# A change to a kernel

A Trainium2 kernel in Tile for eight cores. Each change is traced through the code before it is run; then its result is given, and at the end why.

## The inputs

From the reference program:

~~~python
kernel_name = 'mk_flamingo_gated_d1_seqx_r8_662c69'
~~~

The reference program's inputs, by name, type and shape, before any split over the cores:

~~~text
x: bfloat16 [16, 128, 256]
ctx_2048: bfloat16 [16, 128, 256]
g_xattn: bfloat16 [1]
g_ffn: bfloat16 [1]
L0_xattn_Wq: bfloat16 [256, 256]
L0_xattn_bq: bfloat16 [256]
L0_xattn_Wkv: bfloat16 [256, 512]
L0_xattn_bkv: bfloat16 [512]
L0_xattn_Wp: bfloat16 [256, 256]
L0_xattn_bp: bfloat16 [256]
L0_ffn_router_w: bfloat16 [32, 256]
L0_ffn_expert_bias: bfloat16 [32]
L0_ffn_gate_w: bfloat16 [32, 128, 256]
L0_ffn_up_w: bfloat16 [32, 128, 256]
L0_ffn_down_w: bfloat16 [32, 256, 128]
L0_ffn_shared_gate_w: bfloat16 [128, 256]
L0_ffn_shared_up_w: bfloat16 [128, 256]
L0_ffn_shared_down_w: bfloat16 [256, 128]
~~~

## The kernel

This version passes the check below.

~~~python
import math
import concourse.bass as bass
from concourse import mybir
from concourse.masks import make_identity
F32 = mybir.dt.float32
F16 = mybir.dt.float16
BF = mybir.dt.bfloat16
AF = mybir.ActivationFunctionType
ALU = mybir.AluOpType
AX = mybir.AxisListType
ALLC = ("core_a", "core_b", "hbm")
MAGIC = 12582912.0
LN255 = math.log(255.0)
LN255_HI = 5.5390625
GROUPS = [list(range(8))]
def input_shard_spec():
    return {
        "x": (ALLC, None, None),
        "ctx_2048": (ALLC, None, None),
        "L0_ffn_gate_w": (ALLC, None, None),
        "L0_ffn_up_w": (ALLC, None, None),
        "L0_ffn_down_w": (ALLC, None, None),
    }
def kernel(tc, ins, outs):
    nc = tc.nc
    V, S, G, T = nc.vector, nc.scalar, nc.gpsimd, nc.tensor
    out = outs[0]
    ins = {k: v[:] for k, v in ins.items()}
    with tc.sbuf_pool(name="cst", bufs=1) as cst, tc.sbuf_pool(name="wk", bufs=1) as wk:
        ms = tc.manual_schedule()
        ms.__enter__()
        pk_cm = tc.sbuf_pool(name="pk", bufs=1)
        pk = pk_cm.__enter__()
        ctx_sb = pk.tile([128, 2, 256], BF, name="ctx_sb")
        x_sb = cst.tile([128, 2, 256], BF, name="x_sb")
        wq = pk.tile([128, 2, 256], BF, name="wq")
        wkv = pk.tile([128, 2, 512], BF, name="wkv")
        wp = cst.tile([128, 4, 256], BF, name="wp")
        brow = cst.tile([1, 1024], BF, name="brow")
        gg = cst.tile([128, 2], BF, name="gg")
        rw = cst.tile([32, 256], BF, name="rw")
        eb = cst.tile([1, 32], BF, name="eb")
        wge = pk.tile([128, 5, 256], BF, name="wge")
        wue = pk.tile([128, 5, 256], BF, name="wue")
        wde = pk.tile([128, 5, 2, 128], BF, name="wde")
        nc.sync.dma_start(out=ctx_sb[:], in_=ins["ctx_2048"].rearrange("t p c -> p t c"))
        nc.scalar.dma_start(out=wkv[:], in_=ins["L0_xattn_Wkv"].rearrange("(k p) n -> p k n", p=128))
        nc.sync.dma_start(out=brow[0:1, 0:512], in_=ins["L0_xattn_bkv"][None, :])
        nc.scalar.dma_start(out=x_sb[:], in_=ins["x"].rearrange("t p c -> p t c"))
        nc.sync.dma_start(out=brow[0:1, 512:768], in_=ins["L0_xattn_bq"][None, :])
        nc.sync.dma_start(out=wq[:], in_=ins["L0_xattn_Wq"].rearrange("(k p) n -> p k n", p=128))
        nc.sync.dma_start(out=gg[:, 0:1], in_=ins["g_xattn"][None, :].to_broadcast([128, 1]))
        nc.sync.dma_start(out=gg[:, 1:2], in_=ins["g_ffn"][None, :].to_broadcast([128, 1]))
        nc.sync.dma_start(out=wge[:, 0:4, :], in_=ins["L0_ffn_gate_w"].rearrange("e i d -> i e d"))
        nc.sync.dma_start(out=wue[:, 0:4, :], in_=ins["L0_ffn_up_w"].rearrange("e i d -> i e d"))
        for e in range(4):
            nc.sync.dma_start(out=wde[:, e, :, :], in_=ins["L0_ffn_down_w"][e].rearrange("(b p) i -> p b i", p=128))
        nc.sync.dma_start(out=wge[:, 4, :], in_=ins["L0_ffn_shared_gate_w"])
        nc.sync.dma_start(out=wue[:, 4, :], in_=ins["L0_ffn_shared_up_w"])
        nc.sync.dma_start(out=wde[:, 4, :, :], in_=ins["L0_ffn_shared_down_w"].rearrange("(b p) i -> p b i", p=128))
        nc.sync.dma_start(out=rw[:], in_=ins["L0_ffn_router_w"])
        nc.sync.dma_start(out=eb[:], in_=ins["L0_ffn_expert_bias"][None, :])
        nc.sync.dma_start(out=brow[0:1, 768:1024], in_=ins["L0_xattn_bp"][None, :])
        idb = cst.tile([128, 128], BF, name="idb")
        idh = cst.tile([128, 128], F16, name="idh")
        make_identity(nc, idb[:])
        ones_b = cst.tile([128, 128], BF, name="ones_b")
        V.memset(ones_b[:], 1.0)
        ones_r = cst.tile([1, 256], BF, name="ones_r")
        V.memset(ones_r[:], 1.0)
        ones_f = cst.tile([128, 32], F32, name="ones_f")
        V.memset(ones_f[:], 1.0)
        neg1024 = cst.tile([128, 1], F16, name="neg1024")
        V.memset(neg1024[:], -1024.0)
        eps5 = cst.tile([128, 1], F32, name="eps5")
        V.memset(eps5[:], 1e-5)
        kstA = pk.tile([128, 2, 16, 32], F16, name="kstA")
        kstB = pk.tile([128, 2, 16, 32], F16, name="kstB")
        qst1 = pk.tile([128, 2, 16, 32], F16, name="qst1")
        qstA = pk.tile([128, 2, 16, 32], F16, name="qstA")
        qstB = cst.tile([128, 2, 16, 32], F16, name="qstB")
        wvp = pk.tile([128, 2, 16, 32], BF, name="wvp")
        bvp = pk.tile([1, 16, 32], BF, name="bvp")
        V.memset(kstB[:], 0.0)
        V.memset(kstB[:, :, :, 16:20], 1.0)
        G.memset(bvp[:], 0.0)
        G.memset(wvp[:], 0.0)
        V.memset(wp[:], 0.0)
        for j in range(4):
            nc.sync.dma_start(
                out=wp[32 * j : 32 * j + 16, :, :],
                in_=ins["L0_xattn_Wp"].rearrange("(g j d) n -> j d g n", g=4, j=4)[j],
            )
        ctxT = pk.tile([128, 2, 256], BF, name="ctxT")
        xT = pk.tile([128, 2, 256], BF, name="xT")
        vT = pk.tile([128, 4, 256], F32, name="vT")
        vd = pk.tile([128, 4, 256], F16, name="vd")
        vmine = cst.tile([128, 512], F16, name="vmine")
        vall = cst.tile([128, 8 * 512 + 16], F16, name="vall")
        vm1 = cst.tile([128, 4], F32, name="vm1")
        vm8 = cst.tile([128, 8, 4], F32, name="vm8")
        kmine = [cst.tile([128, 512], F16, name=f"kmine{g}") for g in range(4)]
        kall = [cst.tile([128, 8, 512], F16, name=f"kall{g}") for g in range(4)]
        qT1 = cst.tile([128, 4, 256], F16, name="qT1")
        qTA = cst.tile([128, 4, 256], F16, name="qTA")
        wmine = cst.tile([128, 4 * 768], BF, name="wmine")
        wsh = cst.tile([128, 768], BF, name="wsh")
        wall = cst.tile([128, 8, 4 * 768], BF, name="wall")
        rwT = cst.tile([128, 2, 32], BF, name="rwT")
        wsum = pk.tile([128, 512], F32, name="wsum")
        atH = cst.tile([128, 4, 256], F16, name="atH")
        atL = cst.tile([128, 4, 256], F16, name="atL")
        lsv = cst.tile([128, 4], F32, name="lsv")
        scq = cst.tile([128, 32], F32, name="scq")
        V.memset(vall[:, 4096:4112], 0.0)
        stats = wk.tile([128, 2, 6], F32, name="stats")
        mv = wk.tile([128, 2, 2], F32, name="mv")
        lnv = wk.tile([128, 2], F32, name="lnv")
        rstd = wk.tile([128, 2], F32, name="rstd")
        nmean = wk.tile([128, 2], F32, name="nmean")
        nmr = wk.tile([128, 2], F32, name="nmr")
        cvl = wk.tile([128, 4], F32, name="cvl")
        cv8 = wk.tile([128, 8, 4], F32, name="cv8")
        nmagic = wk.tile([128, 1], F32, name="nmagic")
        tg = cst.tile([128, 2], F32, name="tg")
        vmx = wk.tile([128, 4], F32, name="vmx")
        vrs = wk.tile([128, 4], F32, name="vrs")
        magic = wk.tile([128, 1], F32, name="magic")
        y_sb = [cst.tile([128, 256], BF, name=f"y_sb{t}") for t in range(2)]
        y_all = [cst.tile([128, 8, 256], BF, name=f"y_all{t}") for t in range(2)]
        x2 = [cst.tile([128, 256], F32, name=f"x2_{t}") for t in range(2)]
        hT = [cst.tile([128, 2, 128], F16, name=f"hT{t}") for t in range(2)]
        ebb = cst.tile([128, 32], F32, name="ebb")
        mhalf = cst.tile([128, 1], F32, name="mhalf")
        pbc = [cst.tile([128, 32, 128], F16, name=f"pbc{t}") for t in range(2)]
        pdr = [tc.dram_tile([32, 128], F16, name=f"pdr{t}") for t in range(2)]
        coll = tc.collective(
            replica_groups=GROUPS,
            shared_outs=[vm8[:], cv8[:], vall[:, 0:4096], wall[:]] + [k_[:] for k_ in kall] + [y_[:] for y_ in y_all],
            sems=10,
        )
        cc = coll.__enter__()
        def th(t):
            return t.rearrange("p t h d -> p (t h) d")
        def bc16(sc):
            return sc.unsqueeze(2).to_broadcast([128, 32, 16])
        pa_cm = tc.psum_pool(name="pa", bufs=1)
        pa = pa_cm.__enter__()
        def bank(shape, dtype):
            return pa.tile(shape, dtype, name="st", bufs=4)
        def s1_bank(shape, dtype):
            return pa.tile(shape, dtype, name="s1", bufs=3)
        S.preload_act_table_set("natural_log_exp_and_others")
        pt = bank([128, 2, 256], BF)
        for k in range(2):
            for t in range(2):
                T.transpose(pt[:, k, t * 128 : t * 128 + 128], ctx_sb[:, t, k * 128 : k * 128 + 128], idb[:])
        V.tensor_copy(ctxT[:], pt[:])
        psk = bank([128, 2, 256], F32)
        for t in range(2):
            for k in range(2):
                T.matmul(psk[:, t, :], ctxT[:, k, t * 128 : t * 128 + 128], wkv[:, k, 0:256], start=(k == 0), stop=False)
            T.matmul(psk[:, t, :], ones_r[0:1, 0:128], brow[0:1, 0:256], start=False, stop=True)
        V.tensor_copy(idh[:], idb[:])
        for t in range(2):
            V.bn_stats(stats[:, t, :], x_sb[:, t, :])
            V.bn_aggr(mv[:, t, :], stats[:, t, :])
        V.tensor_scalar(nmean[:], mv[:, :, 0], -1.0, None, op0=ALU.mult)
        S.activation(lnv[:], mv[:, :, 1], AF.Ln, bias=eps5[:], scale=1.0)
        S.activation(rstd[:], lnv[:], AF.Exp, scale=-0.5)
        ptx = bank([128, 2, 256], BF)
        for k in range(2):
            for t in range(2):
                T.transpose(ptx[:, k, t * 128 : t * 128 + 128], x_sb[:, t, k * 128 : k * 128 + 128], idb[:])
        S.copy(xT[:], ptx[:])
        psw = bank([128, 512], F32)
        for k in range(2):
            T.matmul(psw[:, 0:256], ones_b[:], wq[:, k, :], start=(k == 0), stop=(k == 1))
        T.matmul(psw[:, 256:512], ones_r[0:1, 0:128], brow[0:1, 512:768], start=True, stop=True)
        S.copy(wsum[:], psw[:])
        qc = pk.tile([128, 2, 256], F32, name="qc")
        G.tensor_tensor(nmr[:], nmean[:], rstd[:], op=ALU.mult)
        for t in range(2):
            G.tensor_scalar(qc[:, t, :], wsum[:, 0:256], nmr[:, t : t + 1], 0.0, op0=ALU.mult, op1=ALU.add)
        G.tensor_tensor(qc[:], qc[:], wsum[:, 256:512].unsqueeze(1).to_broadcast([128, 2, 256]), op=ALU.add)
        psq = bank([128, 2, 256], F32)
        for t in range(2):
            for k in range(2):
                T.matmul(psq[:, t, :], xT[:, k, t * 128 : t * 128 + 128], wq[:, k, :], start=(k == 0), stop=(k == 1))
        def quant_rows(src, tag):
            am = pk.tile([128, 32], F32, name="am" + tag)
            sc = pk.tile([128, 32], F32, name="sc" + tag)
            rs = pk.tile([128, 32], F32, name="rs" + tag)
            t1 = pk.tile([128, 32, 16], F32, name="t1" + tag)
            s3 = src.rearrange("p t (h d) -> p (t h) d", d=16)
            V.tensor_reduce(am[:], s3, op=ALU.max, axis=AX.X, apply_absolute_value=True)
            V.tensor_scalar(sc[:], am[:], 1.0 / 127.0, 1e-8, op0=ALU.mult, op1=ALU.max)
            V.reciprocal(rs[:], sc[:])
            V.tensor_tensor(t1[:], s3, bc16(rs[:]), op=ALU.mult)
            V.tensor_scalar(t1[:], t1[:], MAGIC, MAGIC, op0=ALU.add, op1=ALU.subtract)
            return t1, sc
        t1k, sck = quant_rows(psk[:], "k")
        kd = pk.tile([128, 32, 16], F32, name="kd")
        V.tensor_tensor(kd[:], t1k[:], bc16(sck[:]), op=ALU.mult)
        S.copy(th(kstA[:])[:, :, 0:16], kd[:])
        G.tensor_copy(th(kstB[:])[:, :, 0:16], kd[:])
        qf = pk.tile([128, 2, 256], F32, name="qf")
        for t in range(2):
            V.scalar_tensor_tensor(qf[:, t, :], psq[:, t, :], rstd[:, t : t + 1], qc[:, t, :], op0=ALU.mult, op1=ALU.add)
        V.tensor_tensor(th(kstA[:])[:, :, 16:32], kd[:], th(kstA[:])[:, :, 0:16], op=ALU.subtract)
        G.tensor_copy(wvp[:, :, :, 0:16], wkv[:, :, 256:512].rearrange("p k (h d) -> p k h d", d=16))
        G.tensor_copy(bvp[0:1, :, 0:16], brow[0:1, 256:512].rearrange("p (h d) -> p h d", d=16))
        G.memset(qstB[:], 0.0)
        G.memset(qstB[:, :, :, 18], LN255_HI)
        G.memset(qstB[:, :, :, 19], LN255 - LN255_HI)
        G.memset(magic[:], MAGIC)
        G.memset(nmagic[:], -MAGIC)
        def k_piece(g):
            ptk = s1_bank([128, 512], F16)
            for i, st in enumerate((kstA, kstB)):
                for t in range(2):
                    T.transpose(
                        ptk[:, i * 256 + t * 128 : i * 256 + t * 128 + 128],
                        st[:, t, 4 * g : 4 * g + 4, :].rearrange("p h d -> p (h d)"),
                        idh[:],
                    )
            S.copy(kmine[g][:], ptk[:])
            cc.remote_dma_broadcast_einops(kall[g][:], kmine[g][:], remote_sem=cc.sems[1 + g], repeat="R p f -> S p R f")
        k_piece(0)
        psv = [bank([128, 2, 256], F32) for _ in range(2)]
        for g in range(4):
            wv = [wvp[:, k, 4 * g : 4 * g + 4, :].rearrange("p h d -> p (h d)") for k in range(2)]
            for k in range(2):
                T.matmul(psv[g // 2][:, g % 2, :], wv[k], ctxT[:, k, :], start=(k == 0), stop=False)
            T.matmul(
                psv[g // 2][:, g % 2, :],
                bvp[0:1, 4 * g : 4 * g + 4, :].rearrange("p h d -> p (h d)"),
                ones_r[0:1, :],
                start=False,
                stop=True,
            )
        t1q, sq_ = quant_rows(qf[:], "q")
        S.copy(th(qst1[:])[:, :, 0:16], t1q[:])
        V.tensor_copy(th(qst1[:])[:, :, 16:32], t1q[:])
        V.tensor_scalar(scq[:], sq_[:], 0.25, None, op0=ALU.mult)
        for j in range(2):
            V.tensor_reduce(vm1[:, 2 * j : 2 * j + 2], psv[j][:], op=ALU.max, axis=AX.X, apply_absolute_value=True)
        cc.remote_dma_broadcast_einops(vm8[:], vm1[:], remote_sem=cc.sems[0], repeat="R p f -> S p R f")
        qd = pk.tile([128, 32, 16], F32, name="qd")
        for g in range(1, 4):
            k_piece(g)
        def q_transposes(st, dst):
            ptq = bank([128, 4, 256], F16)
            for g in range(4):
                for t in range(2):
                    T.transpose(
                        ptq[:, g, t * 128 : t * 128 + 128],
                        st[:, t, 4 * g : 4 * g + 4, :].rearrange("p h d -> p (h d)"),
                        idh[:],
                    )
                if g == 0:
                    S.copy(dst[:, 0, :], ptq[:, 0, :])
            S.copy(dst[:, 1:4, :], ptq[:, 1:4, :])
        q_transposes(qst1, qT1)
        for j in range(2):
            S.copy(vT[:, 2 * j : 2 * j + 2, :], psv[j][:])
        def q_rest1():
            G.tensor_tensor(qd[:], t1q[:], bc16(scq[:]), op=ALU.mult)
            for h_ in range(2):
                S.copy(th(qstA[:])[:, :, 16 * h_ : 16 * h_ + 16], qd[:])
            G.tensor_tensor(th(qstB[:])[:, :, 0:16], qd[:], th(qstA[:])[:, :, 0:16], op=ALU.subtract)
        def q_rest2():
            q_transposes(qstA, qTA)
        def v_scale():
            cc.wait_inc(cc.sems[0], 16, acquire=[vm8[:]])
            V.tensor_reduce(vmx[:], vm8[:].rearrange("p r c -> p c r"), op=ALU.max, axis=AX.X)
            V.tensor_scalar(vmx[:], vmx[:], 1.0 / 127.0, 1e-8, op0=ALU.mult, op1=ALU.max)
            V.reciprocal(vrs[:], vmx[:])
            for g in range(4):
                G.tensor_scalar(vT[:, g, :], vT[:, g, :], vrs[:, g : g + 1], MAGIC, op0=ALU.mult, op1=ALU.add)
            for g in range(4):
                S.activation(vd[:, g, :], vT[:, g, :], AF.Identity, bias=nmagic[:], accum_out=cvl[:, g : g + 1])
            S.activation(lsv[:], vmx[:], AF.Ln)
        def v_send():
            ptv = bank([128, 2, 4, 4, 32], F16)
            for t in range(2):
                for g in range(4):
                    T.transpose(ptv[:, t, g].rearrange("p h d -> p (h d)"), vd[:, g, t * 128 : t * 128 + 128], idh[:])
            S.copy(
                vmine[:].rearrange("p (a d) -> p a d", d=16), ptv[:].rearrange("p t g h d -> p (t g h) d")[:, :, 0:16]
            )
            cc.remote_dma_broadcast_einops(
                vall[:, 0:4096].rearrange("p (r f) -> p r f", r=8), vmine[:], remote_sem=cc.sems[5], repeat="R p f -> S p R f"
            )
            cc.remote_dma_broadcast_einops(cv8[:], cvl[:], remote_sem=cc.sems[9], repeat="R p f -> S p R f")
        def w_prep(e):
            pw = bank([128, 768], BF)
            for b in range(2):
                T.transpose(pw[:, b * 128 : b * 128 + 128], wge[:, e, b * 128 : b * 128 + 128], idb[:])
                T.transpose(pw[:, 256 + b * 128 : 384 + b * 128], wue[:, e, b * 128 : b * 128 + 128], idb[:])
                T.transpose(pw[:, 512 + b * 128 : 640 + b * 128], wde[:, e, b, :], idb[:])
            dst = wmine[:, e * 768 : e * 768 + 768] if e < 4 else wsh[:]
            S.copy(dst, pw[:])
        def w_send():
            cc.remote_dma_broadcast_einops(wall[:], wmine[:], remote_sem=cc.sems[6], repeat="R p f -> S p R f")
            prw = bank([128, 2, 32], BF)
            for k in range(2):
                T.transpose(prw[:, k, :], rw[:, k * 128 : k * 128 + 128], idb[0:32, 0:32])
            S.copy(rwT[:], prw[:])
        def gates1():
            G.tensor_scalar(tg[:], gg[:], -2.0, 80.0, op0=ALU.mult, op1=ALU.min)
            S.activation(tg[:], tg[:], AF.Exp)
            G.tensor_scalar(tg[:], tg[:], 1.0, 1.0, op0=ALU.mult, op1=ALU.add)
        def gates2():
            V.reciprocal(tg[:], tg[:])
            G.tensor_scalar(tg[:], tg[:], 2.0, -1.0, op0=ALU.mult, op1=ALU.add)
        cv = wk.tile([128, 4], F32, name="cv")
        qms, reds, accs, ers = {}, {}, {}, {}
        blocks = [(t, g) for t in range(2) for g in range(4)]
        units = [(t, g, qu, hl) for t, g in blocks for qu in range(4) for hl in range(4)]
        def s1_mm(u):
            t, g, qu, hl = units[u]
            rows = slice(32 * hl, 32 * hl + 32)
            ps = s1_bank([128, 512], F32)
            T.matmul(
                ps[:],
                qT1[rows, g, t * 128 : t * 128 + 128],
                kall[g][rows, 2 * qu : 2 * qu + 2, 0:256],
                start=True,
                stop=True,
                tile_position=(32 * hl, 0),
            )
            return ps
        def s1_red(u, ps):
            t, g, qu, hl = units[u]
            if u % 16 == 0:
                reds[t, g] = wk.tile([128, 4, 4], F32, name="red", bufs=2)
            V.tensor_reduce(reds[t, g][:, hl, qu : qu + 1], ps[:], op=ALU.max, axis=AX.X)
            if u % 16 == 15:
                nm = wk.tile([128, 4], F32, name="nm", bufs=2)
                V.tensor_reduce(nm[:], reds[t, g][:], op=ALU.max, axis=AX.X, negate=True)
                hs = slice(4 * g, 4 * g + 4)
                G.tensor_tensor(nm[:], nm[:], scq[:, t * 16 + 4 * g : t * 16 + 4 * g + 4], op=ALU.mult)
                G.tensor_copy(qstB[:, t, hs, 16], nm[:])
                G.tensor_tensor(qstB[:, t, hs, 17], nm[:], qstB[:, t, hs, 16], op=ALU.subtract)
                pend.append((t, g))
        pend = []
        def qm_flush():
            while pend:
                t, g = pend.pop(0)
                qms[t, g] = wk.tile([128, 128], F16, name="qm", bufs=3)
                ptm = bank([128, 128], F16)
                T.transpose(ptm[:], qstB[:, t, 4 * g : 4 * g + 4, :].rearrange("p h d -> p (h d)"), idh[:])
                S.copy(qms[t, g][:], ptm[:])
        def cv_fin():
            cc.wait_inc(cc.sems[9], 16, acquire=[cv8[:]])
            V.tensor_reduce(cv[:], cv8[:].rearrange("p r c -> p c r"), op=ALU.add, axis=AX.X)
            V.tensor_scalar(cv[:], cv[:], -1024.0, None, op0=ALU.mult)
        later, act_q = [], []
        acc = pa.tile([128, 256], F32, name="acc")
        def pv(t, g, q4, part):
            e, r = ers[t, g, q4]
            for kk in (2 * part, 2 * part + 1):
                kt = q4 * 4 + kk
                for hl in range(4):
                    v0 = kt * 256 + 16 * (4 * g + hl)
                    T.matmul(
                        acc[32 * hl : 32 * hl + 32, 0:128],
                        vall[:, v0 : v0 + 32],
                        r[:, hl, kk * 128 : kk * 128 + 128],
                        start=(kt == 0),
                        stop=(kt == 15),
                        tile_position=(0, 32 * hl),
                        skip_group_check=True,
                    )
            for kk in (2 * part, 2 * part + 1):
                kt = q4 * 4 + kk
                for hl in range(4):
                    T.matmul(
                        acc[32 * hl : 32 * hl + 32, 128:256],
                        ones_f[:],
                        e[:, hl, kk * 128 : kk * 128 + 128],
                        start=False,
                        stop=(kt == 15),
                        tile_position=(0, 32 * hl),
                        skip_group_check=True,
                    )
            if q4 == 3 and part == 1:
                ls = ab.tile([128, 128], F32, name="ls", bufs=2)
                rc = ab.tile([128, 128], F32, name="rc", bufs=2)
                ov = ab.tile([128, 128], F32, name="ov", bufs=2)
                tq = slice(t * 128, t * 128 + 128)
                asb = ab.tile([128, 256], F32, name="asb", bufs=2)
                S.copy(asb[:], acc[:])
                act_q.append(lambda: S.activation(ls[:], asb[:, 128:256], AF.Ln))
                act_q.append(lambda: S.activation(ov[:], asb[:, 0:128], AF.Identity, bias=cv[:, g : g + 1]))
                def last():
                    S.activation(rc[:], ls[:], AF.Exp, scale=-1.0, bias=lsv[:, g : g + 1])
                    later.append(lambda: G.tensor_tensor(ov[:], ov[:], rc[:], op=ALU.mult))
                    later.append(lambda: G.tensor_copy(atH[:, g, tq], ov[:]))
                    later.append(lambda: G.tensor_tensor(atL[:, g, tq], ov[:], atH[:, g, tq], op=ALU.subtract))
                act_q.append(last)
        def mid_hops(t, mbank):
            P = {}
            if t == 0:
                G.memset(mhalf[:], -0.5)
            tq = slice(t * 128, t * 128 + 128)
            def wtile(shape, dtype, name):
                P[name] = wk.tile(shape, dtype, name=name + str(t))
                return P[name]
            def h0():
                pso = mbank([128, 256], F32)
                P["pso"] = pso
                for g in range(4):
                    T.matmul(pso[:], atH[:, g, tq], wp[:, g, :], start=(g == 0), stop=False)
                    T.matmul(pso[:], atL[:, g, tq], wp[:, g, :], start=False, stop=False)
                T.matmul(pso[:], ones_r[0:1, 0:128], brow[0:1, 768:1024], start=False, stop=True)
                if t == 0:
                    pbe = mbank([128, 32], F32)
                    T.matmul(pbe[:], ones_r[0:1, 0:128], eb[:], start=True, stop=True)
                    V.tensor_copy(ebb[:], pbe[:])
            def h1():
                st2 = wtile([128, 6], F32, "st2")
                mv2 = wtile([128, 2], F32, "mv2")
                rs2 = wtile([128, 1], F32, "rs2")
                hf = wtile([128, 256], F32, "hf")
                hh = wtile([128, 256], F16, "hh")
                hl_ = wtile([128, 256], F16, "hl_")
                V.scalar_tensor_tensor(x2[t][:], P["pso"][:], tg[:, 0:1], x_sb[:, t, :], op0=ALU.mult, op1=ALU.add)
                V.bn_stats(st2[:], x2[t][:])
                V.bn_aggr(mv2[:], st2[:])
                V.tensor_scalar(rs2[:], mv2[:, 1:2], 1e-5, None, op0=ALU.add)
                G.tensor_tensor(rs2[:], rs2[:], mhalf[:], op=ALU.pow)
            def h1b():
                rs2, mv2, hf, hh, hl_ = (P[n_] for n_ in ("rs2", "mv2", "hf", "hh", "hl_"))
                V.tensor_scalar(hf[:], x2[t][:], mv2[:, 0:1], rs2[:], op0=ALU.subtract, op1=ALU.mult)
                V.tensor_copy(hh[:], hf[:])
                V.tensor_tensor(hl_[:], hf[:], hh[:], op=ALU.subtract)
            def h2():
                ph = mbank([128, 2, 2, 128], F16)
                hTl = wtile([128, 2, 128], F16, "hTl")
                for j, src in enumerate((P["hh"], P["hl_"])):
                    for k in range(2):
                        T.transpose(ph[:, j, k, :], src[:, k * 128 : k * 128 + 128], idh[:])
                S.copy(hT[t][:], ph[:, 0])
                S.copy(hTl[:], ph[:, 1])
            def h3():
                psl = mbank([128, 32], F32)
                P["psl"] = psl
                for j, src in enumerate((hT[t], P["hTl"])):
                    for k in range(2):
                        T.matmul(psl[:], src[:, k, :], rwT[:, k, :], start=(j == 0 and k == 0), stop=(j == 1 and k == 1))
            def h4():
                ab_ = wtile([128, 32], F32, "ab_")
                ey = wtile([128, 32], F32, "ey")
                S.activation(ab_[:], P["psl"][:], AF.Abs)
                S.activation(ey[:], ab_[:], AF.Exp, scale=-1.0)
            def h5():
                w1 = wtile([128, 32], F32, "w1")
                w2 = wtile([128, 32], F32, "w2")
                sp = wtile([128, 32], F32, "sp")
                V.tensor_scalar(w1[:], P["ey"][:], 1.0, None, op0=ALU.add)
                V.scalar_tensor_tensor(w2[:], w1[:], 1.0, P["ey"][:], op0=ALU.subtract, op1=ALU.subtract)
                V.scalar_tensor_tensor(w2[:], P["psl"][:], 0.0, w2[:], op0=ALU.max, op1=ALU.subtract)
                S.activation(sp[:], w1[:], AF.Ln)
            def h6():
                sp, w2 = P["sp"], P["w2"]
                sco = wtile([128, 32], F32, "sco")
                V.tensor_tensor(sp[:], sp[:], w2[:], op=ALU.add)
                V.tensor_scalar(sp[:], sp[:], 1e-37, None, op0=ALU.max)
                S.activation(sp[:], sp[:], AF.Ln)
                S.activation(sco[:], sp[:], AF.Exp, scale=0.5)
                if t == 1:
                    S.preload_act_table_set("silu_and_others")
            def h6b():
                sco = P["sco"]
                sel_s = wtile([128, 32], F32, "sel_s")
                top = wtile([128, 8], F32, "top")
                pr = wtile([128, 32], F32, "pr")
                ssum = wtile([128, 1], F32, "ssum")
                srec = wtile([128, 1], F32, "srec")
                prh = wtile([128, 32], F16, "prh")
                V.tensor_tensor(sel_s[:], sco[:], ebb[:], op=ALU.add)
                V.max(top[:], sel_s[:])
                V.scalar_tensor_tensor(pr[:], sel_s[:], top[:, 3:4], sco[:], op0=ALU.is_ge, op1=ALU.mult, accum_out=ssum[:])
                V.tensor_scalar(ssum[:], ssum[:], 1e-20, None, op0=ALU.add)
                V.reciprocal(srec[:], ssum[:])
                V.tensor_scalar(prh[:], pr[:], srec[:], None, op0=ALU.mult)
            def h7():
                ppt = mbank([32, 128], F16)
                pT = wtile([32, 128], F16, "pT")
                T.transpose(ppt[:], P["prh"][:], idh[:])
                V.tensor_copy(pT[:], ppt[:])
                nc.sync.dma_start(out=pdr[t][:, :], in_=pT[:])
                nc.sync.dma_start(
                    out=pbc[t][:].rearrange("p e k -> p (e k)"),
                    in_=pdr[t][:, :].rearrange("e k -> (e k)")[None, :].to_broadcast([128, 32 * 128]),
                )
            return [h0, h1, h1b, h2, h3, h4, h5, h6, h6b, h7]
        cc.wait_inc(cc.sems[1], 16, acquire=[kall[0][:]])
        LEAD = 20
        extra = {0: q_rest1, 4: v_scale, 9: q_rest2, 12: v_send, 14: gates1, 18: w_send}
        wp_at = {2: 0, 6: 1, 8: 2, 10: 3, 16: 4}
        nxt = [s1_mm(0), s1_mm(1)]
        for u in range(LEAD):
            if u == 14:
                cc.wait_inc(cc.sems[2], 16, acquire=[kall[1][:]])
            if u + 2 < LEAD:
                nxt.append(s1_mm(u + 2))
            s1_red(u, nxt.pop(0))
            if u in extra:
                extra[u]()
            if u in wp_at:
                w_prep(wp_at[u])
        cc.wait_inc(cc.sems[5], 16, acquire=[vall[:, 0:4096]])
        pk_cm.__exit__(None, None, None)
        egroups = [list(range(i, i + 4)) for i in range(0, 32, 4)] + [[32]]
        items = [(t, eg) for t in range(2) for eg in egroups]
        NI = len(items)
        cs = {}
        def wsl(e):
            return wsh[:] if e == 32 else wall[:, e // 4, (e % 4) * 768 : (e % 4) * 768 + 768]
        def ffn_mm(k, views):
            t, eg = items[k]
            for j, e in enumerate(eg):
                w = wsl(e)
                for part in range(2):
                    for kk in range(2):
                        T.matmul(
                            views[j][:, part * 128 : part * 128 + 128],
                            w[:, part * 256 + kk * 128 : part * 256 + kk * 128 + 128],
                            hT[t][:, kk, :],
                            start=(kk == 0),
                            stop=(kk == 1),
                        )
        def early_up(k):
            tiles = [bank([128, 2, 256], F32) for _ in range(2)]
            ffn_mm(k, [tiles[j // 2][:, j % 2, :] for j in range(4)])
            c = wk.tile([128, 4, 256], F16, name=f"ce{k}")
            for q_, gu in enumerate(tiles):
                V.tensor_scalar(c[:, 2 * q_ : 2 * q_ + 2], gu[:], 7.0, -7.0, op0=ALU.min, op1=ALU.max)
            cs[k] = (c[:, :, 0:128], c[:, :, 128:256], False)
        with tc.sbuf_pool(name="ab", bufs=1) as ab:
            steps = [(t, g, q4) for t, g in blocks for q4 in range(4)]
            LAG = 2
            uu = LEAD
            qm_flush()
            hops0 = mid_hops(0, s1_bank)
            mid_at = {21: 0, 22: 1, 23: 2, 24: 3, 25: 4, 26: 5, 27: 6, 28: 7, 29: 8, 30: 9}
            for i in range(32 + LAG):
                s1p = []
                def one_unit():
                    u = uu + len(s1p)
                    if u < len(units):
                        s1p.append((u, s1_mm(u)))
                if i in (2, 6):
                    cc.wait_inc(cc.sems[4 if i == 6 else 3], 16, acquire=[kall[3 if i == 6 else 2][:]])
                if i < 32:
                    t, g, q4 = steps[i]
                    e = ab.tile([128, 4, 512], F32, name="e", bufs=3)
                    r = ab.tile([128, 4, 512], F16, name="r", bufs=4)
                    ers[t, g, q4] = (e, r)
                    pst = {hl: bank([128, 512], F32) for hl in (2, 3, 0, 1)}
                    def st_mm(hl, kk, part):
                        rows = slice(32 * hl, 32 * hl + 32)
                        kt = q4 * 4 + kk
                        k0 = part * 256 + (kt % 2) * 128
                        rhs = qTA[rows, g, t * 128 : t * 128 + 128] if part == 0 else qms[t, g][rows, :]
                        T.matmul(
                            pst[hl][:, kk * 128 : kk * 128 + 128],
                            kall[g][rows, kt // 2, k0 : k0 + 128],
                            rhs,
                            start=(part == 0),
                            stop=(part == 1),
                            tile_position=(32 * hl, 0),
                        )
                    a_, b_ = (2, 3), (0, 1)
                    one_unit()
                    for kk in range(4):
                        for part in range(2):
                            for hl in a_:
                                st_mm(hl, kk, part)
                            st_mm(0 if kk >= 2 else 1, kk % 2, part)
                        if kk == 1:
                            one_unit()
                    for hl in a_:
                        S.activation(e[:, hl, :], pst[hl][:], AF.Exp)
                    if i >= LAG:
                        pv(*steps[i - LAG], 0)
                    qm_flush()
                    if act_q:
                        act_q.pop(0)()
                    one_unit()
                    for kk in (2, 3):
                        for part in range(2):
                            for hl in b_:
                                st_mm(hl, kk, part)
                    one_unit()
                    for hl in b_:
                        S.activation(e[:, hl, :], pst[hl][:], AF.Exp)
                    if act_q:
                        act_q.pop(0)()
                    G.tensor_scalar(r[:, 2:4], e[:, 2:4], 1.0, 1024.0, op0=ALU.mult, op1=ALU.add)
                    if later:
                        later.pop(0)()
                    G.tensor_scalar(r[:, 0:2], e[:, 0:2], 1.0, 1024.0, op0=ALU.mult, op1=ALU.add)
                for u, ps in s1p:
                    s1_red(u, ps)
                uu += len(s1p)
                if i == 2:
                    cv_fin()
                    gates2()
                if i == 32:
                    cc.wait_inc(cc.sems[6], 16, acquire=[wall[:]])
                if i >= LAG:
                    if i >= 32:
                        pv(*steps[i - LAG], 0)
                    pv(*steps[i - LAG], 1)
                if i in mid_at:
                    hops0[mid_at[i]]()
                if i == 33:
                    early_up(0)
                    early_up(1)
            while act_q:
                act_q.pop(0)()
            while later:
                later.pop(0)()
        pa_cm.__exit__(None, None, None)
        with tc.psum_pool(name="pf", bufs=1) as pf, tc.sbuf_pool(name="fb", bufs=1) as fb:
            def mbank(shape, dtype):
                return pf.tile(shape, dtype, name="m", bufs=2)
            seven = fb.tile([128, 2], F32, name="seven")
            V.memset(seven[:, 0:1], 7.0)
            V.memset(seven[:, 1:2], 14.0)
            gus = {}
            def up(k):
                gus[k] = pf.tile([128, 4, 256], F32, name="gu", bufs=3)
                ffn_mm(k, [gus[k][:, j, :] for j in range(4)])
            def clip(k):
                n = len(items[k][1])
                c = fb.tile([128, 4, 256], F16, name="c", bufs=5)
                V.tensor_scalar(c[:, 0:n], gus[k][:, 0:n], 7.0, -7.0, op0=ALU.min, op1=ALU.max)
                cs[k] = (c[:, :, 0:128], c[:, :, 128:256], False)
            def clip_u(k):
                n = len(items[k][1])
                cu = fb.tile([128, 4, 128], F16, name="cu", bufs=8)
                V.tensor_scalar(cu[:, 0:n], gus[k][:, 0:n, 128:256], 7.0, -7.0, op0=ALU.min, op1=ALU.max)
                cs[k] = cu
            def clip_g(k):
                n = len(items[k][1])
                cg = fb.tile([128, 4, 128], F32, name="cg", bufs=8)
                S.activation(cg[:, 0:n], gus[k][:, 0:n, 0:128], AF.Relu, bias=seven[:, 0:1])
                S.activation(cg[:, 0:n], cg[:, 0:n], AF.Relu, scale=-1.0, bias=seven[:, 1:2])
                cs[k] = (cg, cs[k], True)
            a1s, as_, ss, ys = {}, {}, {}, {}
            def silu(k):
                n = len(items[k][1])
                cg, cu, flip = cs[k]
                ss[k] = fb.tile([128, 4, 128], F16, name="s", bufs=4)
                if flip:
                    S.activation(ss[k][:, 0:n], cg[:, 0:n], AF.Silu, scale=-1.0, bias=seven[:, 0:1])
                else:
                    S.activation(ss[k][:, 0:n], cg[:, 0:n], AF.Silu)
            def prod(k, eng):
                n = len(items[k][1])
                a1s[k] = fb.tile([128, 4, 128], F16, name="a1", bufs=6)
                eng.tensor_tensor(a1s[k][:, 0:n], ss.pop(k)[:, 0:n], cs.pop(k)[1][:, 0:n], op=ALU.mult)
            def mul(k):
                t, eg = items[k]
                if eg[0] == 32:
                    as_[k] = a1s.pop(k)
                    return
                as_[k] = fb.tile([128, 4, 128], F16, name="a", bufs=3)
                V.tensor_tensor(as_[k][:], a1s.pop(k)[:], pbc[t][:, eg[0] : eg[0] + 4, :], op=ALU.mult)
            def down(k):
                t, eg = items[k]
                for j, e in enumerate(eg):
                    if t not in ys:
                        ys[t] = mbank([128, 256], F32)
                    T.matmul(ys[t][:], as_[k][:, j, :], wsl(e)[:, 512:768], start=(e == 0), stop=(e == 32))
                del as_[k]
                if eg[0] == 32:
                    V.scalar_tensor_tensor(y_sb[t][:], ys[t][:], tg[:, 1:2], x2[t][:], op0=ALU.mult, op1=ALU.add)
                    cc.remote_dma_broadcast_einops(
                        y_all[t][:], y_sb[t][:], remote_sem=cc.sems[7 + t], repeat="R p f -> S p R f"
                    )
                    cc.wait_inc(cc.sems[7 + t], 16, acquire=[y_all[t][:]])
                    nc.sync.dma_start(
                        out=out.rearrange("(r t) p c -> p r t c", t=2)[:, :, t, :],
                        in_=y_all[t][:],
                    )
            H = mid_hops(1, mbank)
            up(2)
            clip_u(2)
            clip_g(2)
            up(3)
            clip_u(3)
            clip_g(3)
            H[0]()
            H[1]()
            up(4)
            clip_u(4)
            clip_g(4)
            H[2]()
            up(5)
            clip_u(5)
            clip_g(5)
            up(6)
            H[3]()
            H[4]()
            H[5]()
            H[6]()
            clip_u(6)
            up(7)
            H[7]()
            clip_u(7)
            H[8]()
            clip_g(6)
            clip_g(7)
            up(8)
            clip_u(8)
            clip_g(8)
            H[9]()
            on_act = {10, 12, 14}
            up_at = [0, 1, 2, 4, 5, 7, 8, 10, 11]
            on_dve = {2, 5, 8, 11, 13, 15, 17}
            for j in range(NI + 5):
                if j < NI:
                    silu(j)
                if 0 <= j - 3 < NI:
                    mul(j - 3)
                if j < NI and j not in on_dve:
                    prod(j, G)
                if 0 <= j - 1 < NI and j - 1 in on_dve:
                    prod(j - 1, V)
                if j in up_at:
                    k = 9 + up_at.index(j)
                    up(k)
                    if k in on_act:
                        clip_u(k)
                        clip_g(k)
                    else:
                        clip(k)
                if 0 <= j - 4 < NI:
                    down(j - 4)
        coll.__exit__(None, None, None)
        ms.__exit__(None, None, None)
~~~

## The check

Each version is built for the chip and then run in the instruction-level simulator with its race detector on. The run must end, and the outputs must be finite and agree with the reference within bounds. A version can fail by a data race, a semaphore race, a deadlock, NaN or inf, wrong values, a read of memory that it has not written, or a refusal by the build. The simulator fills memory that was never written with NaN and refuses most reads of bytes that still belong to an earlier tile. Tile gives a tile its slot at its first write; tiles of one tag take their slots in the order in which the code first writes them, while other ready work may be reordered; a deadlock over slots is found when the kernel is built.

## Change 1, to the kernel above

~~~diff
--- before.py
+++ after.py
@@ -247,8 +247,6 @@
             V.tensor_reduce(vm1[:, 2 * j : 2 * j + 2], psv[j][:], op=ALU.max, axis=AX.X, apply_absolute_value=True)
         cc.remote_dma_broadcast_einops(vm8[:], vm1[:], remote_sem=cc.sems[0], repeat="R p f -> S p R f")
         qd = pk.tile([128, 32, 16], F32, name="qd")
-        for g in range(1, 4):
-            k_piece(g)
         def q_transposes(st, dst):
             ptq = bank([128, 4, 256], F16)
             for g in range(4):
@@ -262,6 +260,8 @@
                     S.copy(dst[:, 0, :], ptq[:, 0, :])
             S.copy(dst[:, 1:4, :], ptq[:, 1:4, :])
         q_transposes(qst1, qT1)
+        for g in range(1, 4):
+            k_piece(g)
         for j in range(2):
             S.copy(vT[:, 2 * j : 2 * j + 2, :], psv[j][:])
         def q_rest1():
@@ -546,7 +546,7 @@
             uu = LEAD
             qm_flush()
             hops0 = mid_hops(0, s1_bank)
-            mid_at = {21: 0, 22: 1, 23: 2, 24: 3, 25: 4, 26: 5, 27: 6, 28: 7, 29: 8, 30: 9}
+            mid_at = {23 + h_: h_ for h_ in range(10)}
             for i in range(32 + LAG):
                 s1p = []
                 def one_unit():
@@ -576,13 +576,17 @@
                         )
                     a_, b_ = (2, 3), (0, 1)
                     one_unit()
-                    for kk in range(4):
+                    one_unit()
+                    for kk in (0, 1):
                         for part in range(2):
                             for hl in a_:
                                 st_mm(hl, kk, part)
-                            st_mm(0 if kk >= 2 else 1, kk % 2, part)
-                        if kk == 1:
-                            one_unit()
+                    for kk in (2, 3):
+                        for part in range(2):
+                            for hl in a_:
+                                st_mm(hl, kk, part)
+                            for hl in b_:
+                                st_mm(hl, kk - 2, part)
                     for hl in a_:
                         S.activation(e[:, hl, :], pst[hl][:], AF.Exp)
                     if i >= LAG:
@@ -591,19 +595,19 @@
                     if act_q:
                         act_q.pop(0)()
                     one_unit()
+                    one_unit()
                     for kk in (2, 3):
                         for part in range(2):
                             for hl in b_:
                                 st_mm(hl, kk, part)
-                    one_unit()
                     for hl in b_:
                         S.activation(e[:, hl, :], pst[hl][:], AF.Exp)
-                    if act_q:
-                        act_q.pop(0)()
                     G.tensor_scalar(r[:, 2:4], e[:, 2:4], 1.0, 1024.0, op0=ALU.mult, op1=ALU.add)
                     if later:
                         later.pop(0)()
                     G.tensor_scalar(r[:, 0:2], e[:, 0:2], 1.0, 1024.0, op0=ALU.mult, op1=ALU.add)
+                    if later:
+                        later.pop(0)()
                 for u, ps in s1p:
                     s1_red(u, ps)
                 uu += len(s1p)
~~~

### Trace

1. The diff in order.
- `k_piece(1..3)` moves below `q_transposes(qst1, qT1)`: tags `s1` and `st`, `kmine`, `kall`, `cc.sems[2..4]`.
- `mid_at` becomes 23..32 instead of 21..30: hops of t=0, tag `s1`, `atH`, `atL`, `pdr`, `pbc`.
- The first matmul group: two `one_unit()` calls in front, `st_mm` for heads 0 and 1 regrouped; `pst` banks of tag `st`.
- The second group: two `one_unit()` calls before the `b_` matmuls, none after them.
- One `act_q.pop` per iteration is removed and one `later.pop` is added: `ls`, `ov`, `rc`, `atH`, `atL`.

2. The moved `k_piece`. It writes `ptk = s1_bank(...)`, reads `kstA`, `kstB` and `idh`, copies to `kmine[g]` and sends on `cc.sems[1 + g]`. `q_transposes` writes only a `st` bank and `qT1`. The two tags keep their own orders: `s1` still sees ptk 0, 1, 2, 3, and `st` still sees psv, psv, ptq. The sends stay in the order sems[1], sems[0], sems[2], sems[3], sems[4], and all eight cores run the same program. Could PE stall for good on `qst1`? It comes from V and S work on `qf`, which needs `psq` and `qc`; none of that reads a `kmine` or a later k bank. The wait on `cc.sems[2]` stays at u == 14, after the send. Closed.

3. Coverage of `st_mm`. Old extra calls gave head 1 kk 0,1 and head 0 kk 0,1. New calls: `for kk in (2, 3)` with `st_mm(hl, kk - 2, part)` for hl 0,1 give kk 0,1 for both; the later loop gives kk 2,3. Heads 2,3 get 0,1 and then 2,3. Each of the 4 × 4 column blocks gets exactly part 0 and part 1.

4. Does a start clear an open group? In bank `pst[0]` the order is kk0 part 0 (start), kk0 part 1 (stop), kk1 part 0, kk1 part 1, then kk2 and kk3. The Trainium skill's PSUM page says a first matmul clears written bits over the whole 2 KiB bank in the quadrants it writes, without touching data. Each column block is complete before the next start in its bank, and interleaved calls for other heads go to other banks. Sums are right.

5. Row tiles. The same page warns that different row tiles must not write one bank at once. `pst[hl]` is written only with `tile_position=(32 * hl, 0)`; every s1 unit has its own bank and one row tile. Adjacent units such as hl 0 and hl 1 therefore hit two banks. A reused bank is released by an S exp or a V reduce before the next writer. Closed.

6. Slots of `st` (4). First writes now run 2, 3, 0, 1 where they ran 2, 3, 1, 0. Trip i=3: heads 2,3 take two, heads 0,1 take the other two; `ptm` in `qm_flush` needs one freed by `S.activation(e[:, hl, :], pst[hl][:], AF.Exp)` for heads 2,3, written ahead of it. Trip i=4: heads 2,3 take those freed by the a-exps or by the `ptm` copy, heads 0,1 those freed by the b-exps of i=3. No exp waits on a later PE instruction.

7. Slots of `s1` (3), four units per trip: is there a cycle? Count: old 4 calls, new 4 calls; 20 + 4·27 = 128, so units end at i=26. In a trip u1, u2, u3 take slots and u4 waits for the reduce of u1, which is written at the end of the trip. That reduce needs only u1's matmul and the earlier V queue. Now the b matmuls stand behind u4 on PE; does V's reduce of u1 depend on them? No: it reads `ps` alone, and no V instruction ahead of it in the queue needs this trip's exps. At i=0, units 20..23 follow the reduces of the lead loop. PE resumes once V reaches u1.

8. The same with a hop holding a slot. At i=23 h0 writes `pso` and `pbe`; `pbe` is freed by its own copy, `pso` by h1 at the end of i=24. In i=24, u1 and u2 take the two free slots, u3 waits for u1's reduce, u4 for u2's. Tile takes slots from a free pool at first write, so `pso` is not needed by u2. The V queue is u1..u4 reduces and then h1; no circle. Previously h0 at i=21 and h1 at i=22 met the same four units. h1b at the end of i=25 waits for the G `pow` written in i=24, behind the r ops of i=24, whose exps need only PE work of i=24. The i=26 reduces follow. `ph` is at i=26 after the units; `psl` is at i=27, when no units remain. The pressure is lower than before.

9. Kall waits and qm. Trip i makes units 20+4i to 23+4i. g=2 starts at u=32, i=3, after the wait at i=2; g=3 at u=48, i=7, after i=6. u=31 is reduced at the end of i=2, flushed in i=3 and needed at i=4. Unchanged.

10. `act_q` with one pop. Block (0,0) ends with pv of step 3, part 1, at i=5 and pushes three. Pops: i=6 `ls`, i=7 `ov`, i=8 `last`, which fills `later`; two `later` pops fall in i=8 and one in i=9. The next push is at the end of i=9, so the queue does not grow. For (0,3): push at i=17, pops 18, 19, 20, `later` done at i=21.

11. Does h0 at i=23 read `atH[:, 0:4, 0:128]` before it is written? The last write, `atL` for g=3, is traced at i=21. Closed by two trips.

12. The tail. Block (1,2) pushes at i=29; pops happen only under `if i < 32`, at 30 and 31. Its `last` remains in `act_q` when (1,3) pushes three at i=33. The loops `while act_q` and `while later` drain all four and then six, in order, before `ab` closes. Tags `ls`, `rc`, `ov` and `asb` have two slots and only blocks 6 and 7 are live, each in its own. `H[0]` comes after the drain.

13. The last hops. h6b at i=31 makes `prh`, h7 at i=32 transposes it, and i=33 is the last trip, so all ten run. `early_up(0)` at i=33 reads `hT[0]` from h2 at i=26. `mul(0)` reads `pbc[0]` far later; its DMA is a tracked write. The sends to `pdr` and `pbc` are unchanged.

14. Forecast. The riskiest place is u4 of four units on three `s1` slots, now ahead of the b matmuls and, at i=24, beside a held `pso`. It closes because `V.tensor_reduce(reds[t, g][:, hl, qu : qu + 1], ps[:], ...)` of u1 depends on nothing behind u4. The deferred `last` is closed by `while act_q`. No operand, dtype or shape changed. A pass is expected.

Verdict before the run: it passes the check (chance of passing: 90 in 100).

### Result

The version passed the check.

## Why change 1 passed

A near version read memory that it had not written, or went out of bounds:

~~~text
concourse.bass_interp.WorkerFailure: Worker process crashed during simulation: 1 (exit code 1), 2 (exit code 1), 3 (exit code 1), 4 (exit code 1), 5 (exit code 1), 6 (exit code 1), 7 (exit code 1), 8 (exit code 1)
Worker 1 raised RuntimeError: Attempt to read data for sbuf tensor atL_193 (id: 56) accessed memory that's uninitialized
(The other workers' errors are in this exception's `raised`, and on stderr.)
~~~

From that version to this one:

~~~diff
--- before.py
+++ after.py
@@ -547,5 +547,5 @@
             qm_flush()
             hops0 = mid_hops(0, s1_bank)
-            mid_at = {21: 0, 22: 1, 23: 2, 24: 3, 25: 4, 26: 5, 27: 6, 28: 7, 29: 8, 30: 9}
+            mid_at = {23 + h_: h_ for h_ in range(10)}
             for i in range(32 + LAG):
                 s1p = []
@@ -607,4 +607,6 @@
                         later.pop(0)()
                     G.tensor_scalar(r[:, 0:2], e[:, 0:2], 1.0, 1024.0, op0=ALU.mult, op1=ALU.add)
+                    if later:
+                        later.pop(0)()
                 for u, ps in s1p:
                     s1_red(u, ps)
~~~

The place that decides it is the hand-over from the attention queues to `h0`, which reads `atH[:, g, tq]` and `atL[:, g, tq]` for all four g. Block (0,3) ends with step 15, so its three `act_q` entries are pushed at the end of i=17. With one `act_q.pop(0)()` per trip they run at i=18, 19 and 20, and `last` fills `later` at i=20, ahead of that trip's `later` pops.

The near version had one `later` pop per trip: product at i=20, `atH` at i=21, `atL` at i=22. Its `mid_at = {21: 0, ...}` wrote `h0` at the end of i=21, one trip before the g=3 part of `atL` was written; its run reports `atL_193` uninitialized. A read written in the code before a write is not made to wait for that write; only the write is held behind the read.

Here the second `later.pop(0)()` brings `atL` to i=21 and `mid_at` puts `h0` at i=23. By count either edit alone would suffice (not run). In the kernel before the change, two `act_q` pops per trip ran `last` at i=19, so one `later` pop per trip reached `atL` at i=21, just ahead of `h0` in that trip. The rule comes from the code's trace order and the message.

On a chip. No chip run of this version is shown, and a pass in the simulator leaves that open.

The trace in hindsight. The forecast was right. Steps 10 and 11 decided it: push at i=17, `last` at i=20, `atL` at i=21, `h0` at i=23; all recount correctly. Step 14 named u4 on the three `s1` slots as the riskiest place, while the near run broke at the read of `atL`, which step 11 had closed in two lines. The clean run settles the slot doubts of steps 6 to 8 for this build. Step 8's free-pool remark leans on how the builder hands out slots, not on a printed line.

To carry over. When a change alters how many deferred closures are popped per trip, recount the trip at which the last closure writes its buffer and compare it with the trip at which the consumer is written in the code.
